# A change to a kernel

A Trainium2 kernel in Tile for eight cores. Each change is traced through the code before it is run; then its result is given, and at the end why.

## The inputs

From the reference program:

~~~python
kernel_name = 'mk_seq_postln_d1_jaxref_r4_db6922'
~~~

The reference program's inputs, by name, type and shape, before any split over the cores:

~~~text
L0_attn_x: bfloat16 [4, 1024, 256]
L0_attn_W_DQ: bfloat16 [256, 64]
L0_attn_W_UQ: bfloat16 [64, 256]
L0_attn_W_QR: bfloat16 [64, 128]
L0_attn_W_DKV: bfloat16 [256, 64]
L0_attn_W_UK: bfloat16 [64, 256]
L0_attn_W_UV: bfloat16 [64, 256]
L0_attn_W_KR: bfloat16 [256, 8]
L0_attn_W_O: bfloat16 [256, 256]
L0_ffn_Wg: bfloat16 [256, 8]
L0_ffn_W1: bfloat16 [8, 256, 512]
L0_ffn_b1: bfloat16 [8, 512]
L0_ffn_W2: bfloat16 [8, 512, 256]
L0_ffn_b2: bfloat16 [8, 256]
~~~

## The kernel

This version passes the check below.

~~~python
import math
import ml_dtypes
import numpy as np
from concourse import bass, mybir
BF = mybir.dt.bfloat16
F32 = mybir.dt.float32
ACTF = mybir.ActivationFunctionType
ALU = mybir.AluOpType
S, D, H, E, F = 1024, 256, 16, 8, 512
NQ = S // 2
EPS = 1e-5
CSC = 1.0 / math.sqrt(24.0)
def input_shard_spec():
    return {"L0_attn_x": (("core_a", "core_b"), None, None)}
def _tables():
    bf = ml_dtypes.bfloat16
    inv = np.repeat(10000.0 ** (-np.arange(0, 8, 2) / 8.0), 2)
    place, krp = np.zeros((128, 4, 128)), np.zeros((128, 128))
    for d in range(8):
        for h in range(H):
            place[h * 8 + d, h // 4, 32 * (h % 4) + 16 + d] = 1.0
        for j in range(4):
            krp[d, 32 * j + 16 + d] = krp[8 + d, 32 * j + 16 + d] = 1.0
    cst = np.concatenate([np.eye(128), place.reshape(128, -1), krp], 1)
    p = np.arange(128)[:, None]
    i = np.arange(64)[None, :]
    tabs = []
    for par in range(2):
        m = np.where(p < 64, i >= p, (i >= p - 64) if par else (i > p - 64)).astype(float)
        cols = [m]
        for c in range(4):
            il = np.arange(64)
            tok = []
            for r in range(2):
                kb = 2 * c + r
                tok += [2 * (64 * kb + il) + par, 2 * (64 * kb + il) + 1 - par]
            ang = np.concatenate(tok)[None] * inv[:, None]
            kt = np.zeros((128, 256))
            kt[0:8], kt[8:16] = np.cos(ang), np.sin(ang)
            aq = (2 * (128 * c + np.arange(128)) + par)[None] * np.tile(inv, 16)[:, None]
            cols += [kt, np.cos(aq), np.sin(aq)]
        tabs.append(np.concatenate(cols, 1))
    return cst.astype(bf), np.stack(tabs).astype(bf)
LAT = {"PE": 200.0, "ACT": 170.0, "DVE": 155.0, "POOL": 160.0, "SP": 1900.0, "IN": 0.0}
class Buf:
    def __init__(self, cls, shape, dtype, name):
        self.cls, self.shape, self.dtype, self.name = (cls,) if isinstance(cls, str) else cls, shape, dtype, name
        self.ops, self.slot, self.tile, self.left = [], None, None, 0
    def __getitem__(self, k):
        return self.tile[k]
class Plan:
    def __init__(self, slots, pools, start):
        self.start, self.slots, self.pools = start, slots, pools
        self.ops, self.lw, self.rd = [], {}, {}
    def buf(self, cls, shape, dtype, name):
        return Buf(cls, shape, dtype, name)
    def op(self, key, alts, r=(), w=(), at=0.0, until=math.inf):
        o = dict(key=key, alts=alts, at=at, until=until, deps=set(), bufs=[], done=None, i=len(self.ops))
        for x in r:
            o["deps"] |= {(p, 1) for p in self.lw.get(x, ())}
        for x in w:
            o["deps"] |= {(p, 1) for p in self.lw.get(x, ())} | {(p, 0) for p in self.rd.get(x, ())}
        for x in w:
            self.lw[x], self.rd[x] = [o["i"]], []
        for x in r:
            self.rd.setdefault(x, []).append(o["i"])
        for x in list(r) + list(w):
            if isinstance(x, Buf) and x not in o["bufs"]:
                o["bufs"].append(x)
                x.left += 1
        self.ops.append(o)
        return o["i"]
    def run(self):
        engs = ("PE", "ACT", "DVE", "POOL", "SP", "IN")
        free = {e: self.start.get(e, 0.0) for e in engs}
        slot_at = {c: [0.0] * n for c, n in self.slots.items()}
        todo = sorted(self.ops, key=lambda o: (o["key"], o["i"]))
        ops, order, t = self.ops, [], 0.0
        def ready(o, eng):
            v = o["at"]
            for p, raw in o["deps"]:
                q = ops[p]
                if q["done"] is None:
                    return None
                v = max(v, q["done"] + (LAT[q["eng"]] if q["eng"] != eng else (130.0 if raw and eng in ("DVE", "ACT", "POOL") else 0.0)))
            for b in o["bufs"]:
                if b.slot is None:
                    v = max(v, min(min(slot_at[c]) for c in b.cls))
            return v
        while todo:
            nxt, placed = math.inf, False
            for o in [o for o in todo if o["until"] <= t]:
                todo.remove(o)
                for b in o["bufs"]:
                    b.left -= 1
                    if b.left == 0 and b.slot is not None:
                        slot_at[b.slot[0]][b.slot[1]] = t
            for o in todo:
                if any(ops[p]["done"] is None for p, _ in o["deps"]):
                    continue
                best = None
                for eng, ns, fn in o["alts"]:
                    v = max(ready(o, eng), free[eng])
                    if v <= t:
                        best = (eng, ns, fn)
                        break
                    nxt = min(nxt, v)
                if best is None:
                    continue
                eng, ns, fn = best
                for b in o["bufs"]:
                    if b.slot is None:
                        b.slot = min(((c, s) for c in b.cls for s in range(len(slot_at[c]))), key=lambda cs: slot_at[cs[0]][cs[1]])
                        slot_at[b.slot[0]][b.slot[1]] = math.inf
                o["eng"], o["start"], o["done"], o["fn"] = eng, t, t + ns, fn
                free[eng] = t + ns
                for b in o["bufs"]:
                    b.left -= 1
                    if b.left == 0:
                        slot_at[b.slot[0]][b.slot[1]] = t + ns + LAT[eng]
                order.append(o)
                todo.remove(o)
                placed = True
                break
            if not placed:
                if nxt is math.inf:
                    raise RuntimeError("no schedule: %s" % todo[0]["key"])
                t = nxt
        self.end = max(o["done"] for o in order)
        for o in order:
            for b in o["bufs"]:
                if b.tile is None:
                    b.tile = self.pools[b.slot[0]].tile(b.shape, b.dtype, tag="%s%d" % b.slot, bufs=1, name=b.name)
            o["fn"]()
def mm(n):
    return max(26.0, n * 0.513 + 2.5)
def act(n):
    return 50 + 0.833 * n
def dv(n, rate=1):
    return (62 + n / rate) / 0.96
def kernel(tc, ins, outs):
    nc = tc.nc
    out = outs[0]
    cst_np, tab_np = _tables()
    cst_d = nc.inline_tensor(cst_np, name="kcst")
    tab_d = nc.inline_tensor(tab_np, name="ktab")
    pid = nc.sync.partition_id()
    par = pid % 2
    x = ins["L0_attn_x"]
    ET = mybir.EngineType
    V_, A_, G_, T_ = nc.vector, nc.scalar, nc.gpsimd, nc.tensor
    with (
        tc.sbuf_pool(name="w", bufs=1) as wp,
        tc.sbuf_pool(name="work", bufs=2) as kp,
        tc.psum_pool(name="ps", bufs=1) as ps_,
        tc.manual_schedule(engines={ET.PE, ET.Activation, ET.DVE, ET.Pool, ET.SP}),
    ):
        def W(shape, name, dt=BF):
            return wp.tile(shape, dt, name=name)
        xo, xh = W([128, 4, D], "xo"), W([128, 4, D], "xh")
        xv = x[0, :, :].rearrange("(t p two) d -> two p t d", two=2, p=128)
        tab = W([128, tab_np.shape[2]], "tab")
        mask = tab[:, 0:64]
        def ld_x(a, b):
            nc.sync.dma_start(out=xo[:, a:b], in_=xv[bass.ds(par, 1), :, a:b, :])
            nc.sync.dma_start(out=xh[:, a:b], in_=xv[bass.ds(1 - par, 1), :, a:b, :])
        ld_x(0, 1)
        nc.sync.dma_start(out=tab[:, 0:576], in_=tab_d[bass.ds(par, 1), :, 0:576])
        cst = W([128, cst_np.shape[1]], "cst")
        ident = cst[:, 0:128]
        placeq = [cst[:, 128 + 128 * g : 256 + 128 * g] for g in range(4)]
        placek = cst[:, 640:768]
        wdq = W([128, 2, 128], "wdq")
        wkv = W([128, 2, 128], "wkv")
        wuv = W([128, 256], "wuv")
        wq = W([128, H, 32], "wq")
        wqr = W([128, 2, 128], "wqr")
        wk = W([128, H, 32], "wk")
        nc.scalar.dma_start(out=cst[:, 0:128], in_=cst_d[:, 0:128])
        zt = W([128, 512], "zt")
        V_.memset(zt[:], 0.0)
        V_.memset(wdq[:, :, 64:128], 0.0)
        V_.memset(wkv[:, :, 0:64], 0.0)
        V_.memset(wqr[64:128], 0.0)
        V_.memset(wq[:], 0.0)
        V_.memset(wk[:], 0.0)
        nc.scalar.dma_start(out=wdq[:, :, 0:64], in_=ins["L0_attn_W_DQ"][:, :].rearrange("(k p) n -> p k n", p=128))
        nc.scalar.dma_start(out=wkv[:, :, 64:128], in_=ins["L0_attn_W_DKV"][:, :].rearrange("(k p) n -> p k n", p=128))
        nc.gpsimd.dma_start(out=wkv[:, :, 0:8], in_=ins["L0_attn_W_KR"][:, :].rearrange("(k p) n -> p k n", p=128))
        nc.gpsimd.dma_start(out=wqr[0:64, 0, :], in_=ins["L0_attn_W_QR"][:, :])
        nc.gpsimd.dma_start(out=wq[0:64, :, 0:16], in_=ins["L0_attn_W_UQ"][:, :].rearrange("c (h d) -> c h d", d=16))
        nc.gpsimd.dma_start(out=wk[64:128, :, 0:16], in_=ins["L0_attn_W_UK"][:, :].rearrange("c (h d) -> c h d", d=16))
        nc.scalar.dma_start(out=cst[:, 128:], in_=cst_d[:, 128:])
        nc.scalar.dma_start(out=wuv[64:128, :], in_=ins["L0_attn_W_UV"][:, :])
        QT = [W([128, 4, 128], "QT%d" % t) for t in range(4)]
        KT = [W([128, 4, 256], "KT%d" % c) for c in range(4)]
        V = [W([128, 2, H, 17], "V%d" % c) for c in range(4)]
        G_.memset(wuv[0:64, :], 0.0)
        fixed = {"PZ": [W([128, 2, 512], "PZ%d" % i) for i in range(6)], "csK": [W([128, 256], "csK%d" % i) for i in range(2)]}
        for i in range(2):
            V_.memset(fixed["csK"][i][0:64], 0.0)
        for c in range(4):
            G_.memset(V[c][:, :, :, 16:17], 1.0)
        for i in range(6):
            G_.memset(fixed["PZ"][i][:, :, 0:64], 0.0)
            if i < 4:
                G_.memset(fixed["PZ"][i][:, :, 256:320], 0.0)
        wo = W([128, 2, D], "wo")
        wg = W([128, 2, E], "wg")
        b1r = W([32, 128], "b1r")
        b2s = W([128, D], "b2s")
        w1 = [W([128, 2, 2, F], "w1_%d" % i) for i in range(4)]
        w2 = [W([128, 2, 4, D], "w2_%d" % i) for i in range(4)]
        ld_x(1, 2)
        nc.sync.dma_start(out=tab[:, 576:], in_=tab_d[bass.ds(par, 1), :, 576:])
        ld_x(2, 4)
        nc.sync.dma_start(out=wo[:], in_=ins["L0_attn_W_O"][:, :].rearrange("(k p) n -> p k n", p=128))
        nc.sync.dma_start(out=wg[:], in_=ins["L0_ffn_Wg"][:, :].rearrange("(k p) n -> p k n", p=128))
        nc.sync.dma_start(out=b1r[:], in_=ins["L0_ffn_b1"][:, :].rearrange("e (t p) -> (e t) p", p=128))
        G_.memset(b2s[:], 0.0)
        nc.sync.dma_start(out=b2s[0:8, :], in_=ins["L0_ffn_b2"][:, :])
        for i in range(4):
            e = 2 * i
            nc.sync.dma_start(out=w1[i][:], in_=ins["L0_ffn_W1"][e : e + 2, :, :].rearrange("e (k p) f -> p e k f", p=128))
            nc.sync.dma_start(out=w2[i][:], in_=ins["L0_ffn_W2"][e : e + 2, :, :].rearrange("e (k p) f -> p e k f", p=128))
        iota8 = W([128, 8], "iota8", F32)
        for e in range(E):
            G_.memset(iota8[:, e : e + 1], float(e))
        nhalf = W([128, 1], "nhalf", F32)
        G_.memset(nhalf[:], -0.5)
        pbp = [W([128, 128], "pbp%d" % t) for t in range(4)]
        for t in range(4):
            G_.memset(pbp[t][:], 0.0)
        slots = {"xsc": 2, "xP": 2, "xPT": 2, "PZ": 6, "csK": 2, "S": 1, "O": 1, "Y": 1, "M": 2}
        for nm, n in (("P", 8), ("xT", 2), ("csQ", 2), ("r1", 2), ("rk", 2), ("rq", 2), ("hs", 6)):
            slots[nm] = n
        for nm, n in (("at", 2), ("aT", 2), ("sml", 8), ("pT", 2)):
            slots[nm] = n
        class Fixed:
            def tile(self, shape, dtype, tag, bufs, name):
                return fixed[tag[:-1]][int(tag[-1])]
        pools = {c: (ps_ if c in ("S", "O", "Y", "M") else Fixed() if c in fixed else kp) for c in slots}
        slots["ix"] = 2
        pools["ix"] = kp
        cur = [Plan(slots, pools, {"POOL": 6500.0, "DVE": 2200.0, "ACT": 3600.0})]
        def op(*a, **k):
            return cur[0].op(*a, **k)
        def buf(*a):
            return cur[0].buf(*a)
        def pe(key, ns, fn, r=(), w=(), at=0.0):
            return op(key, [("PE", ns, fn)], r, w, at)
        def dve(key, ns, fn, r=(), w=(), at=0.0):
            return op(key, [("DVE", ns, fn)], r, w, at)
        def land(name, ns):
            op(-1, [("IN", 0.0, lambda: None)], (), [name], at=ns)
        for nm, ns in (("id", 3600), ("wdq", 4300), ("x0", 4800), ("wkv", 4700), ("wqr", 4600), ("tab0", 5600), ("wq", 5400), ("wk", 6200)):
            land(nm, ns)
        for nm, ns in (("place", 6000), ("wuv", 6000), ("x1", 7200), ("tab1", 8500), ("x2", 9500), ("x3", 9500), ("wo", 10500), ("wg", 10500)):
            land(nm, ns)
        for nm, ns in (("b1r", 11000), ("b2", 11500)):
            land(nm, ns)
        for i in range(4):
            land("w1_%d" % i, 14000 + 3200 * i)
            land("w2_%d" % i, 15600 + 3200 * i)
        wu = buf("Y", [128, 512], F32, "wu")
        for i in range(9):
            pe(-1000, 427, lambda: T_.matmul(wu[:], zt[:, 0:128], zt[:], start=True, stop=True), [], [wu], at=700)
        for i in range(120):
            op(
                1e9,
                [("PE", mm(256), lambda: T_.matmul(wu[:, 0:256], zt[:, 0:128], zt[:, 0:256], start=True, stop=True))],
                [],
                [wu],
                until=17000.0,
            )
        def rot_q():
            V_.tensor_scalar_mul(wqr[0:64, 1, 0::2], wqr[0:64, 0, 1::2], -1.0)
            V_.tensor_copy(wqr[0:64, 1, 1::2], wqr[0:64, 0, 0::2])
        def rot_k():
            V_.tensor_scalar_mul(wkv[:, :, 8:16:2], wkv[:, :, 1:8:2], -1.0)
            V_.tensor_copy(wkv[:, :, 9:16:2], wkv[:, :, 0:8:2])
        def place_k():
            V_.tensor_copy(
                wk[0:16].rearrange("c (g j) d -> c g (j d)", g=4), placek[0:16].unsqueeze(1).to_broadcast([16, 4, 128])
            )
        dve(-1, 160, rot_k, ["wkv"], ["wkv"])
        dve(-1, 160, rot_q, ["wqr"], ["wqr"])
        dve(-1, 200, place_k, ["wk", "place"], ["wk"])
        base = [0, 2, 6, 12, 20]
        def copy_op(key, n, o, i, r, w, first="DVE"):
            alts = [("DVE", dv(n), lambda: V_.tensor_copy(o(), i())), ("ACT", act(n), lambda: A_.copy(o(), i()))]
            op(key, alts if first == "DVE" else alts[::-1], r, w)
        def chunk(c):
            key = 10 * (base[c] - 7) if c else -100
            tb = tab[:, 64 + 512 * c : 64 + 512 * c + 512]
            tk = "tab0" if c == 0 else "tab1"
            xT = [buf("xT", [128, 2, 2, 64], BF, "xT%d" % k) for k in range(2)]
            for k in range(2):
                tp = buf("M", [128, 2, 128], BF, "tp")
                def tr(k=k, tp=tp):
                    for hf, src in ((0, xo), (1, xh)):
                        T_.transpose(tp[:, hf, :], src[:, c, k * 128 : (k + 1) * 128], ident)
                pe(key, 2 * mm(128), tr, ["x%d" % c, "id"], [tp])
                copy_op(
                    key,
                    256,
                    lambda k=k: xT[k][:].rearrange("p r h i -> p h r i"),
                    lambda tp=tp: tp[:].rearrange("p h (r i) -> p h r i", i=64),
                    [tp],
                    [xT[k]],
                )
            def xf(k):
                return xT[k][:].rearrange("p r h i -> p (r h i)")
            cp = buf("M", [128, 256], F32, "cp")
            def f_c():
                for k in range(2):
                    T_.matmul(cp[:], wkv[:, k, :], xf(k), start=k == 0, stop=k == 1)
            pe(key, 2 * mm(256), f_c, [xT[0], xT[1], "wkv"], [cp])
            qc = buf("M", [128, 128], F32, "qc")
            def f_qc():
                for k in range(2):
                    T_.matmul(qc[:].rearrange("p (r i) -> p r i", i=64), wdq[:, k, :], xT[k][:, :, 0, :], start=k == 0, stop=k == 1)
            pe(key, 2 * mm(128), f_qc, [xT[0], xT[1], "wdq"], [qc])
            csK = buf("csK", [128, 256], BF, "csK")
            dve(key, dv(256), lambda: V_.tensor_mul(csK[0:16], cp[0:16], tb[0:16, 0:256]), [cp, tk], [csK])
            copy_op(key, 256, lambda: csK[64:128], lambda: cp[64:128], [cp], ["csk%d" % c, csK], "ACT")
            csQ = buf("csQ", [128, 128], BF, "csQ")
            copy_op(key, 128, lambda: csQ[:], lambda: qc[:], [qc], [csQ])
            qp = buf("M", [128, 2, 128], F32, "qp")
            def f_qr():
                for i in range(2):
                    T_.matmul(qp[:, i], wqr[:, i, :], csQ[:], start=True, stop=True)
            pe(key, 2 * mm(128), f_qr, [csQ, "wqr"], [qp])
            r1 = buf("r1", [128, 2, 128], BF, "r1")
            rq = buf("rq", [128, 128], BF, "rq")
            dve(key, dv(256), lambda: V_.tensor_mul(r1[:], qp[:], tb[:, 256:512].rearrange("p (a b) -> p a b", a=2)), [qp, tk], [r1])
            dve(key, dv(128, 2), lambda: V_.tensor_add(rq[:], r1[:, 0], r1[:, 1]), [r1], [rq])
            for gp in range(2):
                kq = key + gp
                qg = buf("M", [128, 2, 128], F32, "qg")
                def f_q(gp=gp, qg=qg):
                    for i in range(2):
                        g = 2 * gp + i
                        T_.matmul(qg[:, i], wq[:, 4 * g : 4 * g + 4, :].rearrange("c h d -> c (h d)"), csQ[:], start=True, stop=False)
                        T_.matmul(qg[:, i], placeq[g], rq[:], start=False, stop=True)
                pe(kq, 4 * mm(128), f_q, [csQ, rq, "wq", "place"], [qg])
                copy_op(kq, 256, lambda gp=gp: QT[c][:, 2 * gp : 2 * gp + 2, :], lambda qg=qg: qg[:], [qg], ["QT%d.%d" % (c, gp)], "ACT")
                kp_ = buf("M", [128, 2, 256], F32, "kps")
                def f_k(gp=gp, kp_=kp_):
                    for i in range(2):
                        g = 2 * gp + i
                        T_.matmul(kp_[:, i], wk[:, 4 * g : 4 * g + 4, :].rearrange("c h d -> c (h d)"), csK[:], start=True, stop=True)
                pe(kq, 2 * mm(256), f_k, [csK, "wk"], [kp_])
                copy_op(kq, 512, lambda gp=gp: KT[c][:, 2 * gp : 2 * gp + 2, :], lambda kp_=kp_: kp_[:], [kp_], ["KT%d.%d" % (c, gp)])
            vps = buf("M", [128, 2, 256], F32, "vps")
            def f_v():
                for r in range(2):
                    T_.matmul(vps[:, r], csK[:, 128 * r : 128 * r + 128], wuv[:], start=True, stop=True)
            pe(key + 2, 2 * mm(256), f_v, [csK, "wuv"], [vps])
            copy_op(
                key + 2,
                512,
                lambda: V[c][:, :, :, 0:16],
                lambda: vps[:].rearrange("p r (h d) -> p r h d", d=16),
                [vps],
                ["V%d" % c],
            )
        b1t = W([128, 32], "b1t", F32)
        b1p = buf("M", [128, 32], BF, "b1p")
        pe(60, 130, lambda: T_.transpose(b1p[:], b1r[:], cst[0:32, 0:32]), ["b1r", "id"], [b1p])
        dve(60, dv(32), lambda: V_.tensor_copy(b1t[:], b1p[:]), [b1p], ["b1t"])
        ost = {}
        def attention(t):
            n_all = 16 * (2 * t + 2)
            cnt = [0]
            o = buf("O", [128, H, 17], F32, "o_ps")
            ost[t] = o
            full = list(range(2 * t))
            parts = [[(g, True, full[:2])] for g in range(4)]
            if t == 0:
                parts = [parts[0] + parts[1], parts[2] + parts[3]]
            if t == 2:
                parts += [[(g, False, full[2:]), (g + 1, False, full[2:])] for g in (0, 2)]
            if t == 3:
                parts += [[(g, False, full[2:])] for g in range(4)]
            for si, step in enumerate(parts):
                key = 10 * (base[t] + si)
                first = step[0][1]
                segs, off = [], 0
                for g, _, kbs in step:
                    if first:
                        segs += [(g, 2 * t + 1, off, off + 64, 64), (g, 2 * t, off + 128, off + 128, 0)]
                        off += 256
                    segs += [(g, kb, off + 128 * i, off + 128 * i, 0) for i, kb in enumerate(kbs)]
                    off += 128 * len(kbs)
                lo, hi, two = 64 if first else 0, off, t == 0
                ncol = off - 64 * len(step) if first else off
                s = buf("S", [128, 4, 512], F32, "s_ps")
                def cols(ap, lo=lo, hi=hi, two=two):
                    return ap.rearrange("p j (g c) -> p j g c", g=2)[:, :, :, 64:256] if two else ap[:, :, lo:hi]
                def qk(s=s, segs=segs):
                    for g, kb, p0, c0, q0 in segs:
                        kc = 128 * (kb % 2)
                        for j in range(4):
                            r = slice(32 * j, 32 * j + 32)
                            T_.matmul(
                                s[:, j, c0 : c0 + 128 - q0], KT[kb // 2][r, g, kc : kc + 128], QT[t][r, g, q0:128], start=True, stop=True
                            )
                cks = sorted({sg[1] // 2 for sg in segs})
                gps = sorted({sg[0] // 2 for sg in segs})
                pe(
                    key,
                    220 + ncol * 0.513,
                    qk,
                    ["KT%d.%d" % (ck, gp) for ck in cks for gp in gps] + ["QT%d.%d" % (t, gp) for gp in gps],
                    [s],
                )
                for hf in range(2):
                    P = buf("PZ" if first else "P", [128, 2, 512], BF, "P")
                    op(
                        key,
                        [
                            (
                                "ACT",
                                act(2 * ncol),
                                lambda s=s, P=P, hf=hf, cols=cols: A_.activation(
                                    cols(P[:]), cols(s[:, 2 * hf : 2 * hf + 2]), ACTF.Exp, scale=CSC
                                ),
                            )
                        ],
                        [s],
                        [P],
                    )
                    for mi in range(len(step) if first else 0):
                        def mk(eng, P=P, mi=mi):
                            seg = P[:, :, 256 * mi + 64 : 256 * mi + 192].rearrange("p j (a b) -> p j a b", b=64)
                            eng.tensor_mul(seg, seg, mask.unsqueeze(1).unsqueeze(1).to_broadcast([128, 2, 2, 64]))
                        al = [("DVE", dv(256, 2), lambda f=mk: f(V_))]
                        if t:
                            al = [("POOL", 640, lambda f=mk: f(G_))] + al
                        op(key, al, [P, "tab0"], [P])
                    def pv(P=P, segs=segs, hf=hf):
                        for g, kb, p0, c0, q0 in segs:
                            for i in range(2):
                                h = 4 * g + 2 * hf + i
                                T_.matmul(
                                    o[:, h, :],
                                    P[:, i, p0 : p0 + 128],
                                    V[kb // 2][:, kb % 2, h, :],
                                    start=cnt[0] == 0,
                                    stop=cnt[0] == n_all - 1,
                                    skip_group_check=True,
                                )
                                cnt[0] += 1
                    pe(key, 27.0 * 2 * len(segs), pv, [P] + ["V%d" % ck for ck in cks], [o])
        def ln(key, dst, src, r, w, g):
            sm = buf("sml", [128, 16], F32, "lnsm")
            dve(key, dv(256), lambda: V_.bn_stats(sm[:, 0:6], src()), r, [sm])
            dve(key, 75, lambda: V_.bn_aggr(sm[:, 6:8], sm[:, 0:6]), [sm], [sm])
            dve(key, 70, lambda: V_.tensor_scalar_add(sm[:, 8:9], sm[:, 7:8], EPS), [sm], [sm])
            op(key, [("POOL", 460, lambda: G_.tensor_tensor(sm[:, 9:10], sm[:, 8:9], nhalf[:], ALU.pow))], [sm], [sm])
            dve(key, dv(256), lambda: V_.tensor_scalar(dst(), src(), sm[:, 6:7], sm[:, 9:10], ALU.subtract, ALU.mult), [sm] + r, w)
        x1 = [W([128, D], "x1_%d" % t) for t in range(4)]
        x1T = [W([128, 2, 128], "x1T%d" % i) for i in range(4)]
        pb = [W([128, 8], "pb%d" % t, F32) for t in range(4)]
        acc = [W([128, D], "acc%d" % t, F32) for t in range(4)]
        xT_of = {t: (t, 0) for t in range(4)}
        okb = W([128, 4, H], "okb")
        ones = W([128, 128], "ones")
        G_.memset(ones[:], 1.0)
        lim = W([128, 4], "lim", F32)
        G_.iota(lim[:], pattern=[[256, 4]], base=2, channel_multiplier=2, allow_small_or_imprecise_dtypes=True)
        dve(50, 100, lambda: V_.reciprocal(lim[:], lim[:]), [], ["lim"])
        dve(50, 200, lambda: V_.tensor_scalar_mul(lim[:], lim[:], 5000.0), ["lim"], ["lim"])
        def post(t, routed=True, check=True):
            key = 10 * base[t + 1] - 5
            o = ost[t]
            sm = buf("sml", [128, 72], F32, "sm")
            rd = sm
            at = buf("at", [128, H, 16], BF, "at")
            dve(key, 165, lambda: V_.reciprocal(sm[:, 0:16].unsqueeze(2), o[:, :, 16:17]), [o], [sm])
            dve(
                key,
                dv(256),
                lambda: V_.tensor_mul(at[:], o[:, :, 0:16], sm[:, 0:16].unsqueeze(2).to_broadcast([128, H, 16])),
                [o, sm],
                [at],
            )
            if check:
                dve(key + 1, 80, lambda: V_.tensor_scalar(sm[:, 16:32], sm[:, 0:16], 1e-7, None, ALU.is_ge), [sm], [sm])
                dve(
                    key + 1,
                    80,
                    lambda: V_.scalar_tensor_tensor(okb[:, t, :], sm[:, 0:16], lim[:, t : t + 1], sm[:, 16:32], ALU.is_le, ALU.mult),
                    [sm, "lim"],
                    ["ok%d" % t],
                )
            ap = buf("M", [128, 2, 128], BF, "aT_ps")
            def f_t():
                atf = at[:].rearrange("p h d -> p (h d)")
                for k in range(2):
                    T_.transpose(ap[:, k, :], atf[:, 128 * k : 128 * k + 128], ident)
            pe(key, 2 * mm(128), f_t, [at], [ap])
            aT = buf("aT", [128, 2, 128], BF, "aT")
            copy_op(key, 256, lambda: aT[:], lambda: ap[:], [ap], [aT])
            wps = buf("M", [128, 256], F32, "w_ps")
            def f_wo():
                T_.matmul(wps[:], ident, xo[:, t, :], start=True, stop=False)
                for k in range(2):
                    T_.matmul(wps[:], aT[:, k, :], wo[:, k, :], start=False, stop=k == 1)
            pe(key, 3 * mm(256), f_wo, [aT, "wo"], [wps])
            ln(key, lambda: x1[t][:], lambda: wps[:], [wps], ["x1_%d" % t], None)
            xt = buf("M", [128, 2, 128], BF, "xt_ps")
            def f_xt():
                for k in range(2):
                    T_.transpose(xt[:, k, :], x1[t][:, 128 * k : 128 * k + 128], ident)
            pe(key, 2 * mm(128), f_xt, ["x1_%d" % t], [xt])
            ui, uo = xT_of[t]
            copy_op(key, 256, lambda: x1T[ui][:, :, uo : uo + 128], lambda: xt[:], [xt], ["x1T%d" % t])
            if routed:
                route(t)
        def route(t):
            key = 10 * base[t + 1] - 5
            ui, uo = xT_of[t]
            lps = buf("M", [128, 8], F32, "l_ps")
            def f_l():
                for k in range(2):
                    T_.matmul(lps[:], x1T[ui][:, k, uo : uo + 128], wg[:, k, :], start=k == 0, stop=k == 1)
            key += 2
            pe(key, 60, f_l, ["x1T%d" % t, "wg"], [lps])
            sr = buf("sml", [128, 64], F32, "sr")
            lg, mx, ixf, ex, m1 = (sr_ for sr_ in (slice(0, 8), slice(8, 16), slice(24, 32), slice(32, 40), slice(40, 48)))
            ixb = buf("ix", [128, 8], mybir.dt.uint32, "ixb")
            def f1():
                V_.tensor_copy(sr[:, lg], lps[:])
            def f2():
                V_.max(sr[:, mx], sr[:, lg])
            def f3():
                V_.tensor_scalar_mul(sr[:, 48:49], sr[:, 8:9], -1.0)
            def f4():
                A_.activation(sr[:, ex], sr[:, lg], ACTF.Exp, bias=sr[:, 48:49], accum_out=sr[:, 49:50])
            def f5():
                V_.max_index(ixb[:], sr[:, mx], sr[:, lg])
            def f6():
                V_.tensor_copy(sr[:, ixf], ixb[:])
            def f7():
                V_.tensor_scalar(sr[:, m1], iota8[:], sr[:, 24:25], None, ALU.is_equal)
            def f8():
                V_.scalar_tensor_tensor(sr[:, m1], iota8[:], sr[:, 25:26], sr[:, m1], ALU.is_equal, ALU.add)
            def f9():
                V_.reciprocal(sr[:, 50:51], sr[:, 49:50])
            def f10():
                V_.scalar_tensor_tensor(pb[t][:], sr[:, ex], sr[:, 50:51], sr[:, m1], ALU.mult, ALU.mult)
            def f11():
                V_.tensor_copy(pbp[t][:, 0:8], pb[t][:])
            dve(key, 80, f1, [lps], [sr])
            dve(key, 80, f2, [sr], [sr])
            dve(key, 80, f3, [sr], ["nm%d" % t, sr])
            dve(key, 80, f5, [sr], [ixb])
            op(key, [("ACT", 100, f4)], [sr], [sr])
            dve(key, 80, f6, [ixb], [sr])
            dve(key, 130, f7, [sr], [sr])
            dve(key, 130, f8, [sr], [sr])
            dve(key, 80, f9, [sr], [sr])
            dve(key, 130, f10, [sr], ["pb%d" % t])
            dve(key, 80, f11, ["pb%d" % t], ["pbp%d" % t])
            key += 1
            pt = buf("M", [128, 128], BF, "pt_ps")
            pT = buf("pT", [128, 128], BF, "pT")
            pe(key, mm(128), lambda: T_.transpose(pt[:], pbp[t][:], ident), ["pbp%d" % t], [pt])
            copy_op(key, 128, lambda: pT[:], lambda: pt[:], [pt], [pT])
            bps = buf("M", [128, 256], F32, "b_ps")
            pe(key, mm(256), lambda: T_.matmul(bps[:], pT[:], b2s[:], start=True, stop=True), [pT, "b2"], [bps])
            dve(key, dv(256), lambda: V_.tensor_add(acc[t][:], bps[:], x1[t][:]), [bps, "x1_%d" % t], ["acc%d" % t])
        def moe(ui, tiles, key, wait=True):
            nt, n = len(tiles), 128 * len(tiles)
            hb = {}
            def first(e):
                for f0 in (0, 2):
                    h = buf(("M", "S") if ui == 3 else "M", [128, 2, n], F32, "h_ps")
                    hs = buf("hs", [128, 2, n], BF, "hs")
                    hb[e, f0] = hs
                    def f_w1(h=h, f0=f0):
                        for i in range(2):
                            for k in range(2):
                                T_.matmul(
                                    h[:, i],
                                    w1[e // 2][:, e % 2, k, 128 * (f0 + i) : 128 * (f0 + i) + 128],
                                    x1T[ui][:, k, :],
                                    start=k == 0,
                                    stop=k == 1,
                                )
                    def ev(is_act, h=h, hs=hs, f0=f0):
                        for i in range(2):
                            b = b1t[:, 4 * e + f0 + i : 4 * e + f0 + i + 1]
                            if is_act:
                                A_.activation(hs[:, i], h[:, i], ACTF.Relu, bias=b)
                            else:
                                V_.tensor_scalar(hs[:, i], h[:, i], b, 0.0, ALU.add, ALU.max)
                    k_ = key + 10 * e
                    pe(k_, 4 * mm(n), f_w1, ["x1T%d" % ui, "w1_%d" % (e // 2)] + (["acc%d" % ui] if wait and e == 0 else []), [h])
                    op(
                        k_,
                        [("ACT", 2 * act(n), lambda f=ev: f(True)), ("DVE", 2 * dv(n), lambda f=ev: f(False))],
                        [h, "b1t"],
                        [hs],
                    )
            def second(e):
                k_ = key + 10 * e + 1
                for i, t in enumerate(tiles):
                    y = buf(("Y", "S") if ui > 1 else "Y", [128, 256], F32, "y_ps")
                    def f_w2(y=y, i=i):
                        for f in range(4):
                            T_.matmul(y[:], hb[e, f // 2 * 2][:, f % 2, 128 * i : 128 * i + 128], w2[e // 2][:, e % 2, f, :], start=f == 0, stop=f == 3)
                    def f_a(y=y, t=t):
                        V_.scalar_tensor_tensor(acc[t][:], y[:], pb[t][:, e : e + 1], acc[t][:], ALU.mult, ALU.add)
                    pe(k_, 4 * mm(256), f_w2, [hb[e, 0], hb[e, 2], "w2_%d" % (e // 2)], [y])
                    dve(k_ - 5, dv(256) + 60, f_a, [y, "pb%d" % t, "acc%d" % t], ["acc%d" % t])
            first(0)
            for e in range(E):
                if e + 1 < E:
                    first(e + 1)
                second(e)
            un, slot = ((0, 0), (0, 1), (1, 0), (2, 0))[ui]
            obs = obt[un]
            for i, t in enumerate(tiles):
                ln(key + 90, lambda i=i: obs[:, slot, :], lambda t=t: acc[t][:], ["acc%d" % t], ["ob%d.%d" % (un, slot)], None)
        unit = ([0, 1], [2], [3])
        obt = [W([128, len(u), 256], "ob%d" % i) for i, u in enumerate(unit)]
        evt = [W([128, 8, len(u) * 256], "ev%d" % i) for i, u in enumerate(unit)]
        evt2 = [W([128, 8, len(u) * 256], "ex%d" % i) for i, u in enumerate(unit)]
        def send(ui, evt=evt):
            tiles, ev_t, obs = unit[ui], evt[ui], obt[ui]
            nt = len(tiles)
            def f():
                with tc.collective(replica_groups=[list(range(8))], shared_outs=[ev_t[:]], sems=1) as cc:
                    (rv,) = cc.sems
                    inc = cc.remote_dma_broadcast_einops(
                        ev_t[:], obs[:].rearrange("p a b -> p (a b)"), remote_sem=rv, repeat="R p f -> S p R f"
                    )
                    cc.wait_inc(rv, inc, acquire=[ev_t[:]])
                for i, t in enumerate(tiles):
                    o = out[:, :, :].rearrange("b (t p two) d -> t p b two d", t=4, p=128, two=2)[t]
                    src = ev_t[:, :, 256 * i : 256 * i + 256].rearrange("p (b two) d -> p b two d", two=2)
                    if nt == 2:
                        for two in range(2):
                            nc.sync.dma_start(out=o[:, :, two], in_=src[:, :, two])
                    elif ui == 2:
                        nc.sync.dma_start(out=o[:, 0:2], in_=src[:, 0:2])
                        nc.scalar.dma_start(out=o[:, 2:4], in_=src[:, 2:4])
                    else:
                        nc.sync.dma_start(out=o, in_=src)
            op(1500 + ui, [("POOL", 1500, f)], ["ob%d.%d" % (ui, i) for i in range(nt)], ["sent%d" % ui])
        mskn, mska = W([128, 2, 128], "mskn"), W([128, 2, 128], "mska", F32)
        def exact_masks():
            m2 = buf("P", [128, 2, 64], BF, "m2")
            mp = buf("M", [128, 128], BF, "mp")
            def f1():
                for i in range(2):
                    V_.tensor_copy(m2[:, i, :], mask)
            def f2():
                V_.memset(mskn[:, 0, :], 1.0)
                V_.memset(mskn[:, 1, :], 0.0)
                V_.tensor_copy(mskn[0:64, 0, :], mp[0:64])
                V_.tensor_copy(mskn[64:128, 1, :], mp[64:128])
                V_.tensor_scalar(mska[:], mskn[:], -1.0, 30000.0, ALU.add, ALU.mult)
            dve(0, 400, f1, [], [m2])
            pe(0, 100, lambda: T_.transpose(mp[:], m2[:].rearrange("p a b -> p (a b)"), ident), [m2], [mp])
            dve(0, 800, f2, [mp], ["mskn"])
        def attention_exact(t):
            nk = 256 * (t + 1)
            o = buf("O", [128, H, 17], F32, "o_ps")
            ost[t] = o
            for h in range(H):
                g, r = h // 4, slice(32 * (h % 4), 32 * (h % 4) + 32)
                s = buf("S", [128, 1024], F32, "s_ps")
                def f_s(s=s, g=g, r=r):
                    for c in range(t + 1):
                        T_.matmul(s[:, 256 * c : 256 * c + 256], QT[t][r, g, :], KT[c][r, g, :], start=True, stop=True)
                pe(0, 600, f_s, [], [s])
                sc = buf("xsc", [128, 1024], F32, "xsc")
                P = buf("xP", [128, 1024], BF, "xP")
                sm = buf("sml", [128, 4], F32, "xm")
                def f_v(s=s, sc=sc, sm=sm):
                    V_.tensor_scalar(sc[:, 0:nk], s[:, 0:nk], 80.0, -80.0, ALU.min, ALU.max)
                    last = sc[:, nk - 256 : nk].rearrange("p (r k) -> p r k", r=2)
                    V_.tensor_mul(last, last, mskn[:])
                    V_.tensor_add(last, last, mska[:])
                    V_.reduce_max(sm[:, 0:1], sc[:, 0:nk], mybir.AxisListType.X)
                    V_.tensor_scalar_mul(sm[:, 1:2], sm[:, 0:1], -CSC)
                dve(0, 3000, f_v, [s, "mskn"], [sc, sm])
                op(
                    0,
                    [("ACT", 900, lambda P=P, sc=sc, sm=sm: A_.activation(P[:, 0:nk], sc[:, 0:nk], ACTF.Exp, scale=CSC, bias=sm[:, 1:2]))],
                    [sc, sm],
                    [P],
                )
                tp = buf("Y", [128, 8, 128], BF, "xtp")
                PT = buf("xPT", [128, 8, 128], BF, "xPT")
                def f_t(P=P, tp=tp):
                    for kb in range(2 * t + 2):
                        T_.transpose(tp[:, kb, :], P[:, 128 * kb : 128 * kb + 128], ident)
                def f_o(PT=PT, h=h):
                    for kb in range(2 * t + 2):
                        T_.matmul(
                            o[:, h, :],
                            PT[:, kb, :],
                            V[kb // 2][:, kb % 2, h, :],
                            start=h == 0 and kb == 0,
                            stop=h == H - 1 and kb == 2 * t + 1,
                            skip_group_check=True,
                        )
                pe(0, 500, f_t, [P], [tp])
                dve(0, 600, lambda PT=PT, tp=tp: V_.tensor_copy(PT[:, 0 : 2 * t + 2], tp[:, 0 : 2 * t + 2]), [tp], [PT])
                pe(0, 250, f_o, [PT], [o])
        for c in range(4):
            chunk(c)
        for t in range(4):
            attention(t)
            post(t)
        for t in range(4):
            moe(t, [t], 1000 + 100 * t, wait=t < 3)
        for ui in range(3):
            send(ui)
        flag = W([128, 4], "flag", mybir.dt.int32)
        fmine, fall = W([128, 2], "fmine"), W([128, 8, 2], "fall")
        fsm = W([128, 2], "fsm", F32)
        def f_flag():
            V_.tensor_reduce(fsm[:], okb[:].rearrange("p (a t) h -> p a (t h)", a=2), mybir.AxisListType.X, ALU.add)
            V_.tensor_copy(fmine[:], fsm[:])
        def f_send():
            with tc.collective(replica_groups=[list(range(8))], shared_outs=[fall[:]], sems=1) as cc:
                (rv,) = cc.sems
                inc = cc.remote_dma_broadcast_einops(fall[:], fmine[:], remote_sem=rv, repeat="R p f -> S p R f")
                cc.wait_inc(rv, inc, acquire=[fall[:]])
        dve(1290, 250, f_flag, ["ok%d" % t for t in range(4)], ["fmine"])
        op(1290, [("POOL", 1500, f_send)], ["fmine"], ["fsent"])
        op(1290, [("IN", 4500, lambda: None)], ["fsent"], ["fall"])
        fps = buf(("M", "S"), [128, 16], F32, "fps")
        pe(1372, 60, lambda: T_.matmul(fps[:], ones[:], fall[:].rearrange("p r f -> p (r f)"), start=True, stop=True), ["fall"], [fps])
        fs2 = buf("sml", [128, 4], F32, "fs2")
        dve(1372, 130, lambda: V_.reduce_sum(fs2[:, 0:1], fps[:], mybir.AxisListType.X), [fps], [fs2])
        dve(1372, 80, lambda: V_.tensor_scalar(flag[:, 0:1], fs2[:, 0:1], -1.0, 65536.0, ALU.mult, ALU.add), [fs2], ["flag"])
        regs = {}
        def f_load():
            regs["bad"] = nc.values_load(
                flag[0:1, 0:1], min_val=0, max_val=65536, skip_runtime_bounds_check_because="65536 minus a count of at most 65536 ones"
            )
        op(1372, [("IN", 100, f_load)], ["flag"], ["bad"], at=0)
        cur[0].run()
        print('PLAN', cur[0].end, [(k, sum(o['done'] - o['start'] for o in cur[0].ops if o.get('eng') == k)) for k in ('PE', 'ACT', 'DVE', 'POOL')])
        with tc.If(regs["bad"] > 0):
            def part(f, *a, **k):
                cur[0] = Plan(slots, pools, {})
                f(*a, **k)
                cur[0].run()
            part(exact_masks)
            for t in range(4):
                part(attention_exact, t)
                part(post, t, check=False)
                part(moe, t, [t], 1000)
            for ui in range(3):
                part(send, ui, evt2)
~~~

## The check

Each version is built for the chip and then run in the instruction-level simulator with its race detector on. The run must end, and the outputs must be finite and agree with the reference within bounds. A version can fail by a data race, a semaphore race, a deadlock, NaN or inf, wrong values, a read of memory that it has not written, or a refusal by the build. The simulator fills memory that was never written with NaN and refuses most reads of bytes that still belong to an earlier tile. Tile gives a tile its slot at its first write; tiles of one tag take their slots in the order in which the code first writes them, while other ready work may be reordered; a deadlock over slots is found when the kernel is built.

## Change 1, to the kernel above

~~~diff
--- before.py
+++ after.py
@@ -83,9 +83,9 @@
                 if q["done"] is None:
                     return None
                 v = max(v, q["done"] + (LAT[q["eng"]] if q["eng"] != eng else (130.0 if raw and eng in ("DVE", "ACT", "POOL") else 0.0)))
-            for b in o["bufs"]:
-                if b.slot is None:
-                    v = max(v, min(min(slot_at[c]) for c in b.cls))
+            new = [b.cls for b in o["bufs"] if b.slot is None]
+            for i, cls in enumerate(new):
+                v = max(v, sorted(x for c in cls for x in slot_at[c])[new[:i].count(cls)])
             return v
         while todo:
             nxt, placed = math.inf, False
@@ -231,7 +231,7 @@
         pbp = [W([128, 128], "pbp%d" % t) for t in range(4)]
         for t in range(4):
             G_.memset(pbp[t][:], 0.0)
-        slots = {"xsc": 2, "xP": 2, "xPT": 2, "PZ": 6, "csK": 2, "S": 1, "O": 1, "Y": 1, "M": 2}
+        slots = {"xsc": 2, "xP": 2, "xPT": 2, "PZ": 6, "csK": 2, "S": 2, "O": 1, "Y": 1, "M": 2}
         for nm, n in (("P", 8), ("xT", 2), ("csQ", 2), ("r1", 2), ("rk", 2), ("rq", 2), ("hs", 6)):
             slots[nm] = n
         for nm, n in (("at", 2), ("aT", 2), ("sml", 8), ("pT", 2)):
@@ -370,6 +370,7 @@
         pe(60, 130, lambda: T_.transpose(b1p[:], b1r[:], cst[0:32, 0:32]), ["b1r", "id"], [b1p])
         dve(60, dv(32), lambda: V_.tensor_copy(b1t[:], b1p[:]), [b1p], ["b1t"])
         ost = {}
+        halves = (0, 1)
         def attention(t):
             n_all = 16 * (2 * t + 2)
             cnt = [0]
@@ -395,27 +396,30 @@
                     off += 128 * len(kbs)
                 lo, hi, two = 64 if first else 0, off, t == 0
                 ncol = off - 64 * len(step) if first else off
-                s = buf("S", [128, 4, 512], F32, "s_ps")
                 def cols(ap, lo=lo, hi=hi, two=two):
                     return ap.rearrange("p j (g c) -> p j g c", g=2)[:, :, :, 64:256] if two else ap[:, :, lo:hi]
-                def qk(s=s, segs=segs):
+                cks = sorted({sg[1] // 2 for sg in segs})
+                gps = sorted({sg[0] // 2 for sg in segs})
+                need = ["KT%d.%d" % (ck, gp) for ck in cks for gp in gps] + ["QT%d.%d" % (t, gp) for gp in gps]
+                ss = [buf("S", [128, 2, 512], F32, "s_ps") for _ in range(2)]
+                def qk(js, ss=ss, segs=segs):
                     for g, kb, p0, c0, q0 in segs:
                         kc = 128 * (kb % 2)
-                        for j in range(4):
+                        for j in js:
                             r = slice(32 * j, 32 * j + 32)
                             T_.matmul(
-                                s[:, j, c0 : c0 + 128 - q0], KT[kb // 2][r, g, kc : kc + 128], QT[t][r, g, q0:128], start=True, stop=True
+                                ss[j // 2][:, j % 2, c0 : c0 + 128 - q0],
+                                KT[kb // 2][r, g, kc : kc + 128],
+                                QT[t][r, g, q0:128],
+                                start=True,
+                                stop=True,
                             )
-                cks = sorted({sg[1] // 2 for sg in segs})
-                gps = sorted({sg[0] // 2 for sg in segs})
-                pe(
-                    key,
-                    220 + ncol * 0.513,
-                    qk,
-                    ["KT%d.%d" % (ck, gp) for ck in cks for gp in gps] + ["QT%d.%d" % (t, gp) for gp in gps],
-                    [s],
-                )
+                if t not in halves:
+                    pe(key, 220 + ncol * 0.513, lambda f=qk: f(range(4)), need, ss)
                 for hf in range(2):
+                    s = ss[hf]
+                    if t in halves:
+                        pe(key + hf, 220 + ncol * 0.513, lambda f=qk, hf=hf: f((2 * hf, 2 * hf + 1)), need, [s])
                     P = buf("PZ" if first else "P", [128, 2, 512], BF, "P")
                     op(
                         key,
@@ -424,7 +428,7 @@
                                 "ACT",
                                 act(2 * ncol),
                                 lambda s=s, P=P, hf=hf, cols=cols: A_.activation(
-                                    cols(P[:]), cols(s[:, 2 * hf : 2 * hf + 2]), ACTF.Exp, scale=CSC
+                                    cols(P[:]), cols(s[:]), ACTF.Exp, scale=CSC
                                 ),
                             )
                         ],
@@ -461,10 +465,10 @@
             op(key, [("POOL", 460, lambda: G_.tensor_tensor(sm[:, 9:10], sm[:, 8:9], nhalf[:], ALU.pow))], [sm], [sm])
             dve(key, dv(256), lambda: V_.tensor_scalar(dst(), src(), sm[:, 6:7], sm[:, 9:10], ALU.subtract, ALU.mult), [sm] + r, w)
         x1 = [W([128, D], "x1_%d" % t) for t in range(4)]
-        x1T = [W([128, 2, 128], "x1T%d" % i) for i in range(4)]
+        x1T = [W([128, 2, n], "x1T%d" % i) for i, n in enumerate((256, 128, 128))]
         pb = [W([128, 8], "pb%d" % t, F32) for t in range(4)]
         acc = [W([128, D], "acc%d" % t, F32) for t in range(4)]
-        xT_of = {t: (t, 0) for t in range(4)}
+        xT_of = {0: (0, 0), 1: (0, 128), 2: (1, 0), 3: (2, 0)}
         okb = W([128, 4, H], "okb")
         ones = W([128, 128], "ones")
         G_.memset(ones[:], 1.0)
@@ -577,7 +581,7 @@
             hb = {}
             def first(e):
                 for f0 in (0, 2):
-                    h = buf(("M", "S") if ui == 3 else "M", [128, 2, n], F32, "h_ps")
+                    h = buf(("M", "S") if ui == 2 else "M", [128, 2, n], F32, "h_ps")
                     hs = buf("hs", [128, 2, n], BF, "hs")
                     hb[e, f0] = hs
                     def f_w1(h=h, f0=f0):
@@ -598,7 +602,7 @@
                             else:
                                 V_.tensor_scalar(hs[:, i], h[:, i], b, 0.0, ALU.add, ALU.max)
                     k_ = key + 10 * e
-                    pe(k_, 4 * mm(n), f_w1, ["x1T%d" % ui, "w1_%d" % (e // 2)] + (["acc%d" % ui] if wait and e == 0 else []), [h])
+                    pe(k_, 4 * mm(n), f_w1, ["x1T%d" % t for t in tiles] + ["w1_%d" % (e // 2)] + (["acc%d" % t for t in tiles] if wait else []), [h])
                     op(
                         k_,
                         [("ACT", 2 * act(n), lambda f=ev: f(True)), ("DVE", 2 * dv(n), lambda f=ev: f(False))],
@@ -608,7 +612,7 @@
             def second(e):
                 k_ = key + 10 * e + 1
                 for i, t in enumerate(tiles):
-                    y = buf(("Y", "S") if ui > 1 else "Y", [128, 256], F32, "y_ps")
+                    y = buf(("Y", "S") if ui else "Y", [128, 256], F32, "y_ps")
                     def f_w2(y=y, i=i):
                         for f in range(4):
                             T_.matmul(y[:], hb[e, f // 2 * 2][:, f % 2, 128 * i : 128 * i + 128], w2[e // 2][:, e % 2, f, :], start=f == 0, stop=f == 3)
@@ -621,10 +625,9 @@
                 if e + 1 < E:
                     first(e + 1)
                 second(e)
-            un, slot = ((0, 0), (0, 1), (1, 0), (2, 0))[ui]
-            obs = obt[un]
+            obs = obt[ui]
             for i, t in enumerate(tiles):
-                ln(key + 90, lambda i=i: obs[:, slot, :], lambda t=t: acc[t][:], ["acc%d" % t], ["ob%d.%d" % (un, slot)], None)
+                ln(key + 90, lambda i=i: obs[:, i, :], lambda t=t: acc[t][:], ["acc%d" % t], ["ob%d.%d" % (ui, i)], None)
         unit = ([0, 1], [2], [3])
         obt = [W([128, len(u), 256], "ob%d" % i) for i, u in enumerate(unit)]
         evt = [W([128, 8, len(u) * 256], "ev%d" % i) for i, u in enumerate(unit)]
@@ -718,8 +721,9 @@
         for t in range(4):
             attention(t)
             post(t)
-        for t in range(4):
-            moe(t, [t], 1000 + 100 * t, wait=t < 3)
+        moe(0, [0, 1], 1000)
+        moe(1, [2], 1200)
+        moe(2, [3], 1400, wait=False)
         for ui in range(3):
             send(ui)
         flag = W([128, 4], "flag", mybir.dt.int32)
@@ -758,6 +762,7 @@
             for t in range(4):
                 part(attention_exact, t)
                 part(post, t, check=False)
-                part(moe, t, [t], 1000)
+            for ui in range(3):
+                part(moe, ui, unit[ui], 1000)
             for ui in range(3):
                 part(send, ui, evt2)
~~~

### Trace

1. Hunks in order.
 - `ready` now ranks free slots, so an op needing two new buffers of one class waits for both.
 - `slots["S"]` goes from 1 to 2.
 - `halves = (0, 1)` is added.
 - `attention` replaces `[128,4,512]` by two `[128,2,512]` tiles `ss`. It issues per half for t in 0, 1 and jointly for t in 2, 3.
 - The exp reads `cols(s[:])`.
 - `x1T` becomes three tiles of 256, 128 and 128 columns, and `xT_of` is remapped.
 - `moe` takes units: `h` uses S when `ui == 2`, `y` uses S when `ui` is nonzero, every expert reads `acc` when `wait`, and `obs = obt[ui]`.
 - The main calls become three, and the `If` body runs `moe` per unit after all posts.

2. PSUM space. S0 and S1 hold 2·512·4 = 4096 B each, two banks apiece, so four banks. O is 16·17·4 = 1088 B, one bank. Y is at most 2 KiB, one bank. M0 and M1 are at most 2 KiB, two banks. The sum is 8 of 8. The exact path's `s` of `[128, 1024]` F32 is 4096 B, which fits an S slot. `h` for unit 0 is `[128,2,256]` F32, 2048 B, exactly one bank. SBUF grows only by `hs`: six slots from 512 to 1024 B, or 3 KiB. `x1T` keeps 2048 B in all. The large tiles add up to roughly 150 KiB, well under 208 KiB.

3. The `ready` index. For t=2, `w=ss` gives `new = [("S",), ("S",)]`, so i=0 reads sorted entry 0 and i=1 reads entry 1 of a two-entry list. The placement loop marks the first slot `math.inf` before choosing the second, so the two tiles get different slots. Does any op take three new buffers of one class? None in the printed code does, so the index stays in range.

4. Do different row tiles now share a PSUM bank? j=0 writes `ss[0][:,0]`, j=1 `ss[0][:,1]`, j=2 `ss[1][:,0]` and j=3 `ss[1][:,1]`. Each `[:, j % 2, :]` is 2048 B, one bank, so four row groups write four banks. The Trainium skill's PSUM page says row tiles must not write one bank at once, and these do not. With halves, half 1 of one step may later land in a slot half 0 used. The planner reuses a slot only at `b.left == 0`, after the exp has been emitted, so the new tile follows the old one's readers.

5. Columns read by the exp. For t=0, step 0 has segments at c0=64 (64 wide), 128, 320 (64 wide) and 384. `cols` reads 64:256 of each 256-column half, all written. For t=1, c0 = 64, 128, 256 and 384 cover 64:512. For the last full step of t=3, four key blocks (`full[2:]`) cover 0:512 with lo=0. Each half writes the same column set for its own two j, so no PSUM byte is read unwritten.

6. The zero padding in `PZ`. Only slots 0 to 3 have columns 256:320 zeroed, and t=0 needs that. t=0 makes four P buffers, and the slot choice is the minimum `slot_at`, so never-used slots at 0.0 come first: 0, 1, 2, 3. Could a t=1 exp come between? t=1 keys start at 20 against 0, 1, 10 and 11. `KT1` also needs `x1` (7200) and `tab1` (8500), after chunk 0's inputs at about 6200. With two S slots the t=0 halves still go first, and t=1 reaches 256:320 only in its own buffers later.

7. `cnt` in `pv` advances at emission. Per t the count is 4 groups · 4 heads · (2t+2), which equals `n_all`. The halves do not change how many `pv` calls there are.

8. Unit indices. Post 0 writes `x1T[0][:, :, 0:128]`, post 1 writes `128:256`, post 2 `x1T[1]` and post 3 `x1T[2]`. `route` reads with the same `ui, uo`. `f_w1` for unit 0 streams `x1T[0][:, k, :]`, 256 columns, after `x1T0` and `x1T1` are both listed as reads. `f_w2` takes `hb[...][:, f % 2, 128*i : 128*i+128]`, i=0 for tile 0 and i=1 for tile 1. `ln` writes `obs[:, i, :]` under `ob0.0`, `ob0.1`, `ob1.0` and `ob2.0`, the names `send` lists. Every index has its writer.

9. Accumulation in `h`: i=0 runs k=0,1 and stops, then i=1 starts in the same bank. The second `start` clears the bits, not the data, and the first group is finished by then.

10. Dependencies from `wait` on every expert. Build order is first(0), first(1), second(0), first(2), second(1). So h(2) reads `acc` after f_a(0), and f_a(1) waits on h(2) as its reader. All edges point to earlier indices, so the dependency graph has no cycle. Slots remain. For unit 0, y(e,t0) holds Y until h(e+1) has run; h(e+1) needs M. Last trip: f_a(7) has no later first, so it is free.

11. Can units 0 and 1 jam each other? Each is limited to experts e and e+1, hence at most four `hs` apiece, eight against six slots. If six are filled and two h's sit in M, all eight h's have run, so no f_a waits for one. Y drains, `hb` is freed and the evictions proceed. If fewer h's have run, an `hs` slot is free and M drains. No jam there.

12. Can unit 2, with `wait=False`, jam the plan? Its h's may fill M and S while its y's wait for `acc3`, whose `pt` and `bps` need M. A jam needs six `hs` full, both M held by waiting h's, and Y, S0 and S1 blocked. Route(3) has keys 197 and 198 and takes M first whenever one frees; its chain is roughly 4 µs. Filling three y's, six `hs` and two M with unit 2 costs about 14·0.27 + 3·0.54 = 5.4 µs of PE, without units 0 and 1, which have lower keys and take PE time. y2(0), key 1401, also precedes h2(1), key 1410, when both are ready. The estimate leans against a jam but cannot exclude one; it would show as `no schedule`.

13. Attention t=3 needs both S slots at once while y1 may take one. Every y1 holder ends through f_a1, and unit 1 is bounded, so the wait is finite.

14. The `If` body. Each `part` makes a fresh plan. `acc`, `pb` and `x1T` are per tile or per column range, so running all posts before the units overwrites nothing still needed. `moe` defaults to `wait=True`; with no writer of `acc` in that plan, the read adds only the reader order of step 10. Unit 0 alone: M turns over through `hs`, and Y alternates t0, t1 by key 1001 before 1011.

15. The flag exchange and sends may be emitted in another relative order, but the plan holds no core-dependent value, so every core emits the same order.

16. Weighing: no wrong index, unwritten byte or bank overlap was found. The riskiest new access is the pair of S tiles written by four row groups, closed by `ss[j // 2][:, j % 2, ...]`. The residual doubt is a slot jam in the planner with unit 2, which would be a build-time deadlock. The forecast is a pass.

Verdict before the run: it passes the check (chance of passing: 78 in 100).

### Result

The version passed the check.

## Why change 1 passed

A near version deadlocked:

~~~text
concourse.bass_interp.DeadlockException: Deadlock detected!
Tile s_ps_881 (needed by I-884, InstMatmult from kernel.py::410) is waiting for a slot of tag 'S0' of pool 'ps' (bufs=1); all of that tag's slots are held by s_ps_880.
If the tiles on a line above must be live at the same time, raise bufs= for their tag or give some of them another tag.
Core 0, ins I-885, InstMatmult from kernel.py::410 deadlocked waiting for instruction I-884, InstMatmult from kernel.py::410 to start in instruction I-885
Core 0, ins I-886, InstMatmult from kernel.py::410 deadlocked waiting for instruction I-885, InstMatmult from kernel.py::410 to start in instruction I-886
[cut]
~~~

From that version to this one:

~~~diff
--- before.py
+++ after.py
@@ -84,7 +84,7 @@
                     return None
                 v = max(v, q["done"] + (LAT[q["eng"]] if q["eng"] != eng else (130.0 if raw and eng in ("DVE", "ACT", "POOL") else 0.0)))
-            for b in o["bufs"]:
-                if b.slot is None:
-                    v = max(v, min(min(slot_at[c]) for c in b.cls))
+            new = [b.cls for b in o["bufs"] if b.slot is None]
+            for i, cls in enumerate(new):
+                v = max(v, sorted(x for c in cls for x in slot_at[c])[new[:i].count(cls)])
             return v
         while todo:
~~~

The fragile place is the joint score op of t = 2 and t = 3: `pe(key, ..., lambda f=qk: f(range(4)), need, ss)` needs two new S tiles at once, and S has two slots of one tile each (`bufs=1`).

The rule comes from the code. `ready` must see as many free slots as the op has new buffers of that class. This version does: for i = 1 it takes entry 1 of the sorted `slot_at["S"]`, so the op waits until both are free. The placement loop marks S0 `math.inf`, then finds S1.

The near version tested only `min(min(slot_at[c]) for c in b.cls)`. With S0 free and S1 held, the op passes. The first tile sets S0 to `math.inf`, both entries are now infinite, and `min` returns the first, S0 again. The message fits: `s_ps_881` waits for `'S0'`, held by `s_ps_880`, likely the two tiles of one `ss`. `qk` goes through j = 0 to 3 inside each segment, so j = 2 needs the second tile before the first one's exp can run. That exp also needs the j = 0 and 1 matmuls of the later segments, which come after I-884 on the same engine, so S0 is never released; I-885 and I-886 queue behind I-884.

In the starting kernel one `s` per op and one S slot made the single minimum enough.

On a chip. No chip run of this version is shown, and a pass in the simulator leaves that open.

The trace in hindsight. The forecast was right. Step 3 decided it: the sorted index asks for "entry 1 of a two-entry list", and marking `math.inf` then separates the tiles. The sorted index is what the near version lacked; it had the `math.inf` marking. Two clauses are false, though their conclusions stand. Step 11's "If fewer h's have run, an `hs` slot is free" misses the case of seven: six can fill `hs` and the seventh sit in M, and then the other M slot takes the eighth. Step 14's "no writer of `acc` in that plan" overlooks `f_a`, which writes `acc` there with the edges of step 10; only the writer in `route` is in another plan. The recount agrees: 8 banks, 16·(2t+2) PV matmuls, keys 197 and 198, 14·0.27 + 3·0.54 = 5.4 µs.

Step 12 rested on an estimated 4 µs chain and step 6 on timing for the zeroed `PZ` slots; the pass settles the jam for this plan and shows no bad result from the slots. Step 16 ranked the bank layout above the slot pairing, the place the near version broke. The step 14 body, if `bad` was zero, was not run.

To carry over. When one planned op begins to take two new buffers of the same slot class, check that the readiness test counts that many free slots, and trace the slot choice when only one is free.
